# A change to a kernel

A Trainium2 kernel in raw Bass. Each change is traced through the code before it is run; then its result is given, and at the end why.

## The inputs

The reference program's inputs, by name, type and shape:

~~~text
x: float32 [16, 128, 256]
ctx_1024: float32 [16, 128, 256]
g_xattn: float32 [2]
g_ffn: float32 [2]
L0_xattn_Wq: float32 [256, 256]
L0_xattn_bq: float32 [256]
L0_xattn_Wk: float32 [256, 256]
L0_xattn_bk: float32 [256]
L0_xattn_Wv: float32 [256, 256]
L0_xattn_bv: float32 [256]
L0_xattn_Wo: float32 [256, 256]
L0_xattn_bo: float32 [256]
L0_ffn_shared_w1: float32 [512, 256]
L0_ffn_shared_w2: float32 [256, 512]
L0_ffn_expert_w1: float32 [8, 512, 256]
L0_ffn_expert_w2: float32 [8, 256, 512]
L0_ffn_router_w: float32 [8, 256]
L0_ffn_ln_gamma: float32 [256]
L0_ffn_ln_beta: float32 [256]
L1_xattn_gamma_media: float32 [256]
L1_xattn_beta_media: float32 [256]
L1_xattn_gamma_lat: float32 [256]
L1_xattn_beta_lat: float32 [256]
L1_xattn_Wq: float32 [256, 1024]
L1_xattn_bq: float32 [1024]
L1_xattn_Wkv: float32 [256, 2048]
L1_xattn_bkv: float32 [2048]
L1_xattn_Wo: float32 [1024, 256]
L1_xattn_bo: float32 [256]
L1_ffn_proj_w: float32 [8, 256]
L1_ffn_proj_b: float32 [8]
L1_ffn_expert_bias: float32 [8]
L1_ffn_fc1_w: float32 [8, 512, 256]
L1_ffn_fc1_b: float32 [8, 512]
L1_ffn_fc2_w: float32 [8, 256, 512]
L1_ffn_fc2_b: float32 [8, 256]
L1_ffn_sh1_w: float32 [1024, 256]
L1_ffn_sh1_b: float32 [1024]
L1_ffn_sh2_w: float32 [256, 1024]
L1_ffn_sh2_b: float32 [256]
~~~

## The kernel

This version passes the check below. Parts that the changes do not touch are left out, as marked.

~~~python
from contextlib import ExitStack
import concourse.bass as bass
from concourse import mybir
F32 = mybir.dt.float32
F32R = mybir.dt.float32r
BF16 = mybir.dt.bfloat16
I32 = mybir.dt.int32
U32 = mybir.dt.uint32
ALU = mybir.AluOpType
ACT = mybir.ActivationFunctionType
AX = mybir.AxisListType
P = 128
LN_EPS = 1e-5
PARTS3 = ((0, 0), (0, 1), (1, 0))
def at_least(eng, sem, value):
    if isinstance(value, int) and value <= 0:
        return
    eng.wait_ge(sem, value)
# ... lines 19 to 50 left out
        ins = dve.scalar_tensor_tensor(out=v[:, 0:twice], in0=a[:, 0:twice], scalar=LN_EPS, in1=v[:, 0:twice], op0=ALU.mult, op1=ALU.add)
# ... lines 52 to 65 left out
def program(nc, A, out):
    NB, S, D = A["x"].shape
    assert S == P and D == 256
    KD = D // P
    ctx = ExitStack()
    def sb(name, shape, dt=F32, where=ctx, side="left"):
        return where.enter_context(nc.sbuf_tensor(name, shape, dt, side=side))
    def ps(name, shape, dt=F32, where=ctx):
        return where.enter_context(nc.psum_tensor(name, shape, dt))
    def sem(name, where=ctx):
        return where.enter_context(nc.semaphore(name))
    with ctx:
        x_sb = sb("x_sb", [P, NB, D])
# ... lines 79 to 82 left out
        gates = sb("gates", [P, 4])
# ... lines 84 to 88 left out
        g = dict(nc=nc, A=A, sb=sb, ps=ps, sem=sem, NB=NB, D=D, KD=KD, x_sb=x_sb, ctx_sb=ctx_sb, ident=ident,
                 gates=gates, x_mean=x_mean, x_rstd=x_rstd, c_mean=c_mean, c_rstd=c_rstd,
                 x_stats=x_stats, c_stats=c_stats, nt=nt)
        cleared = set()
        with ExitStack() as over, ExitStack() as ahead, ExitStack() as early:
            NE, F, _ = A["L0_ffn_expert_w1"].shape
            KF = F // P
            m0 = dict(w1t=sb("m0_w1t", [P, NE + 1, KD, F], F32R, early), w2t=sb("m0_w2t", [P, NE + 1, KF, D], F32R, early),
# ... lines 97 to 100 left out
                      xg=nc.dram_tensor("m0_sorted", ((NB + NE) * P, D), F32, kind="Internal").ap())
            attention_0(**g, m0=m0, both=(stats[:], mean[:], rstd[:], [t[:] for t in nt2], NB))
            begun = mixture_0(**g, over=over, ahead=ahead, cleared=cleared, m0=m0)
# ... lines 104 to 111 left out
def attention_0(nc, A, sb, ps, sem, NB, D, KD, x_sb, ctx_sb, ident, gates, x_mean, x_rstd, c_mean, c_rstd,
                x_stats, c_stats, nt, m0, both):
    NH = 16
    HD = D // NH
    NG = 4
    NQK, NV = 3, 4
    NE, F = A["L0_ffn_expert_w1"].shape[:2]
    KF = F // P
    NHALF, NRAW = 2 * (NE + 1), 3
    w1t, w2t, s1, s2, ones, zeros, xg = (m0[n] for n in ("w1t", "w2t", "s1", "s2", "ones", "zeros", "xg"))
    with ExitStack() as c:
        W = {n: sb(f"a0_w{n}", [P, KD, D], F32, c) for n in "qkvo"}
        bqk = sb("a0_bqk", [P, 2, KD], F32, c)
        bv, bo = sb("a0_bv", [P, D], F32, c), sb("a0_bo", [P, D], F32, c)
# ... lines 126 to 137 left out
        nmax = sb("a0_nmax", [P, NG, NG], F32, c)
# ... lines 139 to 145 left out
        sums = [sb(f"t_sums{i}", [P, KF], F32, c) for i in range(2)]
# ... lines 147 to 152 left out
        psS = [ps(f"a0_psS{j}", [P, NG, P], F32, c) for j in range(2)]
# ... lines 154 to 166 left out
        def steps(do):
# ... lines 168 to 178 left out
        with nc.Block() as block:
# ... lines 180 to 261 left out
            def _(act):
# ... lines 263 to 287 left out
                def maxima(i):
                    act.wait_ge(s["nmt_done"], i + 1)
                    at_least(act, s["st_done"], 2 * i)
                    act.activation(nmT[:], psX[:, 0, :], ACT.Copy).then_inc(s["nmc_done"], 1)
                def exps(i, ph):
# ... lines 293 to 297 left out
                    ins.then_inc(s["exp_done"], 1)
# ... lines 299 to 306 left out
                def keep(h):
# ... lines 308 to 310 left out
                    act.activation(dst, psQ[:].rearrange("p a m t -> p (a m t)").bitcast(BF16), ACT.Copy).then_inc(s["kept"], 1)
                def keep_scale(h):
                    e = half(h)[0]
                    act.wait_ge(s["spread"], second(h) + 1)
                    act.activation(s2[:, e, :], psX[:, 0:2, :].rearrange("p a t -> p (a t)"), ACT.Copy).then_inc(s["s2_done"], 1)
# ... lines 316 to 334 left out
            def _(dve):
# ... lines 336 to 355 left out
                dve.tensor_copy(sel[:], pick[:, 0, :].unsqueeze(2).to_broadcast([P, NG, P])).then_inc(s["sel_done"], 1)
# ... lines 357 to 360 left out
                dve.tensor_scalar(bo[:], bo[:], gates[:, 0:1], None, ALU.mult).then_inc(s["bo_done"], 1)
                def normed(i):
                    at_least(dve, s["tx_done"], i - 1)
                    dve.tensor_scalar(xn[i % 2][:], x_sb[:, i, :], x_mean[:, i:i + 1], x_rstd[:, i:i + 1],
                                      ALU.subtract, ALU.mult).then_inc(s["xn_done"], 1)
                def values(i):
                    dve.wait_ge(s["v_done"], i + 1)
                    if i == 0:
                        dve.wait_ge(s["zeroed"], 1)
# ... lines 370 to 376 left out
                def maximum(i, ph):
# ... lines 378 to 381 left out
                    ins.then_inc(s["max_done"], 1)
                def split(i):
                    dve.wait_ge(s["max_done"], 2 * i + 2)
                    if i == 0:
                        dve.wait_ge(s["zeroed"], 1)
                    at_least(dve, s["nmt_done"], i)
                    dve.tensor_copy(nmw[:, :, 0:NG], nmax[:]).then_inc(s["nm_hi"], 1)
                    dve.wait_ge(s["nm_hi"], i + 1)
                    dve.tensor_tensor(nmw[:, :, NG:2 * NG], nmax[:], nmw[:, :, 0:NG].bitcast(F32), ALU.subtract).then_inc(s["nm_done"], 1)
                def heads_out(i):
                    dve.wait_ge(s["pv_done"], i + 1)
                    dve.reciprocal(rec[:], psO[:, 1, :, :]).then_inc(s["rec_done"], 1)
# ... lines 394 to 396 left out
                def residual(i):
                    dve.wait_ge(s["y_done"], i + 1)
                    dve.wait_ge(s["resid_done"], i + 1)
                    dve.scalar_tensor_tensor(out=x_sb[:, i, :], in0=psV[:, 1, :], scalar=gates[:, 0:1],
                                             in1=x_sb[:, i, :], op0=ALU.mult, op1=ALU.add).then_inc(s["x_done"], 1)
# ... lines 402 to 404 left out
                def magnitudes(h):
# ... lines 406 to 412 left out
                    dve.tensor_scalar(mag, sums[h % 2][:, 0:rows], 1.0 / width, 1e-5, ALU.mult, ALU.max).then_inc(s["mag_done"], 1)
# ... lines 414 to 458 left out
            def _(pe):
# ... lines 460 to 472 left out
                def value(i):
# ... lines 474 to 480 left out
                    ins.then_inc(s["v_done"], 1)
# ... lines 482 to 525 left out
                def weigh(i):
                    pe.wait_ge(s["exp_done"], 2 * i + 2)
                    pe.wait_ge(s["vs_done"], i + 1)
                    at_least(pe, s["o_done"], i)
                    if i == 0:
                        pe.wait_ge(s["zeroed"], 1)
# ... lines 532 to 600 left out
def mixture_0(nc, A, sb, ps, sem, NB, D, KD, x_sb, ctx_sb, ident, gates, x_mean, x_rstd, c_mean, c_rstd,
# ... lines 602 to 604 left out
    KF = F // P
    NT = NB + NE
# ... lines 607 to 609 left out
    yg = nc.dram_tensor("m0_expert_out", (NT * P, D), F32, kind="Internal").ap()
    n_sb = sb("m0_n", [P, NB, D], F32, over, "right")
    prob = sb("m0_prob", [P, NB], F32, over, "right")
    pos = sb("m0_pos", [P, NB], U32, over, "right")
    NH = A["L1_xattn_bq"].shape[0] // P
    weights = dict(bq=sb("a1_bq", [P, NH], F32, over, "right"), bk=sb("a1_bk", [P, NH], F32, over, "right"),
                   bv=sb("a1_bv", [P, NH], F32, over, "right"), bo=sb("a1_bo", [P, D], F32, over, "right"),
                   gam=sb("a1_gam", [P, 2, D], F32, over, "right"), bet=sb("a1_bet", [P, 2, D], F32, over, "right"))
    with ExitStack() as c:
        owner = sb("m0_owner", [P, NT], I32, c)
# ... lines 620 to 628 stand in the diff
    return dict(n_sb=n_sb, prob=prob, pos=pos, yg=yg, weights=weights, loaded=loaded)
def front_0(nc, sb, ps, sem, NB, NT, D, KD, KF, NE, x_sb, ident, gates, x_stats, x_mean, x_rstd, nt, normed_ahead, n_sb,
            prob, pos, owner, w1t, w2t, s1, s2, gamma, beta, router, ones, upper, xg, scattered, cleared):
    SH, NQ, PAIRS = NE, KF // 2, NB // 2
    SLOTS = 2
    with ExitStack() as c:
        hT = [sb(f"m0_hT{n}", [P, KD, NB, P], F32R, c) for n in ("hi", "lo")]
        g = [sb(f"s0_g{i}", [P, KF, 2 * P], F32, c) for i in range(2)]
        gs = [[sb(f"s0_g{n}{i}", [P, KF, 2 * P], F32R, c) for n in ("hi", "lo")] for i in range(2)]
# ... lines 638 to 640 left out
        logits, shifted, expd, match, hot, rank, tot = (sb(f"r0_{n}", [P, NB, NE], F32, c)
                                                        for n in "logits shifted exp match hot rank tot".split())
# ... lines 643 to 649 left out
        after, nown = sb("r0_after", [P, NT, NE], F32, c), sb("r0_nown", [P, NT], F32, c)
        psN = [ps(f"m0_psN{i}", [P, KD, 2, P], F32, c) for i in range(SLOTS)]
        psH = [[ps(f"s0_psH{i}{q}", [P, 2, 2 * P], F32, c) for q in range(NQ)] for i in range(2)]
        psY = [ps(f"s0_psY{i}", [P, 2, D], F32, c) for i in range(2)]
# ... lines 654 to 661 left out
        with nc.Block() as block:
# ... lines 663 to 735 left out
            def _(act):
                def stage_rows(i):
# ... lines 738 to 745 left out
                    act.activation(hT[0][:, :, pair(i), :], h[i % SLOTS][:], ACT.Copy).then_inc(s["h_hi"], 1)
                def silu(i, b, first=False):
# ... lines 748 to 755 left out
                    for q in range(NQ):
# ... lines 757 to 760 left out
                        act.activation(gs[b][0][:, own, :], g[b][:, own, :], ACT.Copy).then_inc(s["g_hi"], 1)
# ... lines 762 to 766 left out
                act.activation(expd[:], shifted[:], ACT.Exp).then_inc(s["exp_done"], 1)
# ... lines 768 to 771 left out
            def _(dve):
                k = Steps(dve, s["steps"])
                late = slice(normed_ahead, NB)
                norms = (x_stats[:, late, :], x_mean[:, late], x_rstd[:, late], [t[:, late] for t in nt], NB - normed_ahead)
                def row(b):
                    dve.tensor_scalar(n_sb[:, b, :], x_sb[:, b, :], x_mean[:, b:b + 1], x_rstd[:, b:b + 1],
                                      ALU.subtract, ALU.mult).then_inc(s["row_done"], 1)
# ... lines 779 to 782 left out
                def rows_in():
                    steps, ahead = norm_length(1), normed_ahead // 2
# ... lines 785 to 793 left out
                def choose():
# ... lines 795 to 802 left out
                    dve.tensor_tensor(shifted[:], logits[:], by_token(top[:]), ALU.subtract).then_inc(s["shifted_done"], 1)
# ... lines 804 to 824 left out
                def probabilities():
                    dve.wait_ge(s["exp_done"], 1)
# ... lines 827 to 829 left out
                def split(i, b, first=False):
                    for q in range(NQ):
                        own = slice(2 * q, 2 * q + 2)
                        dve.wait_ge(s["g_hi"], i * NQ + q + 1)
                        if not first and q == 0:
                            dve.wait_ge(s["down"], (i - 1) * 2)
                        dve.tensor_tensor(gs[b][1][:, own, :], g[b][:, own, :], gs[b][0][:, own, :].bitcast(F32), ALU.subtract)\
                           .then_inc(s["g_lo"], 1)
                def keep(i):
                    dve.wait_ge(s["added"], i)
                    for j in range(2):
                        dve.wait_ge(s["down"], i * 2 + j + 1)
                        dve.tensor_tensor(y[:, j, :], psY[j][:, 0, :], s2g[:], ALU.mult).then_inc(s["kept"], 1)
                    dve.wait_ge(s["kept"], i * 2 + 2)
                    dve.tensor_tensor(x_sb[:, bass.ds(i * 2, 2), :], x_sb[:, bass.ds(i * 2, 2), :], y, ALU.add).then_inc(s["added"], 1)
# ... lines 845 to 852 left out
                dve.tensor_scalar(s2g[:], s2[:, SH, :], gates[:, 2:3], None, ALU.mult).then_inc(s["s2g"], 1)
# ... lines 854 to 856 left out
                for j in range(2):
                    dve.tensor_tensor(y[:, j, :], psY[j][:, 0, :], s2g[:], ALU.mult).then_inc(s["kept"], 1)
                dve.wait_ge(s["kept"], 2)
                dve.tensor_tensor(x_sb[:, 0:2, :], x_sb[:, 0:2, :], y, ALU.add).then_inc(s["added"], 1)
# ... lines 861 to 870 left out
def expert_tiles(nc, sb, ps, sem, NB, NT, D, KD, KF, SH, s2, s1, w1t, w2t, gamma, beta, ident, owner,
                 xg, yg, scattered, A, weights, loaded):
    F = KF * P
    with ExitStack() as c:
# ... lines 875 to 877 left out
        hs = [[sb(f"e0_h{n}{i}", [P, KD, P], F32R, c) for n in ("hi", "lo")] for i in range(2)]
        u = [sb(f"e0_u{i}", [P, F], F32, c) for i in range(2)]
        g = [sb(f"e0_g{i}", [P, KF, P], F32, c) for i in range(2)]
        gs = [[sb(f"e0_g{n}{i}", [P, KF, P], F32R, c) for n in ("hi", "lo")] for i in range(2)]
# ... lines 882 to 885 left out
        psY = [ps(f"e0_psY{i}", [P, D], F32, c) for i in range(2)]
# ... lines 887 to 890 left out
        def steps(step):
# ... lines 892 to 895 left out
        with nc.Block() as block:
            @block.sync
            def _(sp):
# ... lines 899 to 903 left out
                def store(j):
                    sp.wait_ge(s["y_done"], j + 1)
                    sp.dma_start(yg.rearrange("(t p) d -> t p d", p=P)[j], y[j % 2][:]).then_inc(y_out[j % 2], 16)
                def load_weights(n):
                    NI = A["L1_xattn_Wq"].shape[1]
                    if n < 2:
                        own = slice(n * NI, (n + 1) * NI)
                        sp.dma_start(weights["kv"][:, :, own], A["L1_xattn_Wkv"].rearrange("(k p) n -> p k n", p=P)[:, :, own])\
                          .then_inc(loaded["kv"], 16)
                    elif n == 2:
                        sp.dma_start(weights["q"][:], A["L1_xattn_Wq"].rearrange("(k p) n -> p k n", p=P)).then_inc(loaded["q"], 16)
                    else:
                        sp.dma_start(weights["o"][:], A["L1_xattn_Wo"].rearrange("(h p) n -> p h n", p=P)).then_inc(loaded["o"], 16)
                def load_small():
                    NI = A["L1_xattn_Wq"].shape[1]
# ... lines 919 to 941 left out
            def _(pe):
# ... lines 943 to 949 left out
                def up(j):
                    b = j % 2
                    e = pe.value_load(owner[0:1, j:j + 1], min_val=0, max_val=SH - 1)
                    pe.wait_ge(s["split"], j + 1)
# ... lines 954 to 983 left out
            def _(act):
# ... lines 985 to 992 left out
                def up_out(j):
# ... lines 994 to 996 left out
                    act.activation(u[b][:], psH[b][:], ACT.Copy).then_inc(s["up_out"], 1)
# ... lines 998 to 1014 left out
            def _(dve):
                def split(j):
                    b = j % 2
                    dve.wait_ge(s["scaled"], j + 1)
                    at_least(dve, s["up"], j - 1)
                    k = Steps(dve, s["steps"], j)
                    k.step(dve.tensor_copy(hs[b][0][:], h[b][:]))
                    dve.tensor_tensor(hs[b][1][:], h[b][:], hs[b][0][:].bitcast(F32), ALU.subtract).then_inc(s["split"], 1)
                def split2(j):
# ... lines 1024 to 1028 left out
                    dve.tensor_tensor(gs[b][1][:], g[b][:], gs[b][0][:].bitcast(F32), ALU.subtract).then_inc(s["split2"], 1)
                def out(j):
# ... lines 1031 to 1034 left out
                    dve.tensor_tensor(y[b][:], psY[b][:], s2[:, e, :], ALU.mult).then_inc(s["y_done"], 1)
# ... lines 1036 to 1047 left out
def attention_1(nc, A, sb, ps, sem, NB, D, KD, x_sb, ctx_sb, ident, gates, x_mean, x_rstd, c_mean, c_rstd,
                x_stats, c_stats, nt, ahead, cleared, begun, m1, m):
    DH = 128
    NI = A["L1_xattn_Wq"].shape[1]
    NH = NI // DH
    PAIRS = NB // 2
    scale = float(DH) ** -0.5
    with ExitStack() as c:
        wq, wk = ([w[:, n, :].rearrange("p (k n) -> p k n", k=KD) for n in range(2)] for w in (m["w1"], m["w2"]))
        nw = [sb(f"a1_nw{n}", [P, KD, NH, D], F32R, c) for n in ("hi", "lo")]
        bq, bk, bv, bo, gam, bet = (begun["weights"][n] for n in "bq bk bv bo gam bet".split())
        centred = sb("a1_centred", [P, 2, D], F32, c)
# ... lines 1060 to 1066 stand in the diff
            dve.wait_ge(gathered[i], 16)
            dve.scalar_tensor_tensor(out=x_sb[:, i, :], in0=results[:, i, :], scalar=prob[:, i:i + 1],
                                     in1=x_sb[:, i, :], op0=ALU.mult, op1=ALU.add).then_inc(combined, 1)
        def norm(dve, b, n, centre, normed):
            for m_, (src, mean) in enumerate(((ctx_sb, c_mean), (x_sb, x_mean))):
                ins = dve.scalar_tensor_tensor(out=centred[:, m_, :], in0=src[:, b, :], scalar=mean[:, b:b + 1],
                                               in1=gam[:, m_, :], op0=ALU.subtract, op1=ALU.mult)
            ins.then_inc(centre, 1)
            dve.wait_ge(centre, n)
            for m_, rstd in enumerate((c_rstd, x_rstd)):
                ins = dve.scalar_tensor_tensor(out=kv[b % 2][:, m_, :], in0=centred[:, m_, :], scalar=rstd[:, b:b + 1],
                                               in1=bet[:, m_, :], op0=ALU.mult, op1=ALU.add)
            ins.then_inc(normed, 1)
            dve.wait_ge(normed, n)
        with ExitStack() as r:
            rawq, rawkv, rawo = (begun["weights"][n] for n in ("q", "kv", "o"))
# ... lines 1083 to 1091 stand in the diff
            with nc.Block() as block:
                @block.sync
                def _(sp):
                    sp.wait_ge(small_in, 128)
                @block.tensor
                def _(pe):
                    pe.wait_ge(kv_in, 32)
                    for j in range(NH // 2):
                        at_least(pe, s["v_done"], j - 1)
                        for t in range(2):
                            for a in range(KD):
                                cols = slice(NI + (2 * j + t) * DH, NI + (2 * j + t + 1) * DH)
# ... lines 1104 to 1120 stand in the diff
                    act.activation(flat(wq[0]), flat(rawq[:]), ACT.Copy, scale=scale).then_inc(s["q_hi"], 1)
                    act.wait_ge(kv_in, 32)
                    act.activation(wk[0], rawkv[:, :, 0:NI], ACT.Copy).then_inc(s["k_hi"], 1)
# ... lines 1124 to 1144 stand in the diff
                                             op0=ALU.mult, op1=ALU.subtract)
                    dve.wait_ge(s["k_hi"], 1)
                    dve.tensor_tensor(wk[1], rawkv[:, :, 0:NI], wk[0].bitcast(F32), ALU.subtract)
                    for i in range(READY):
                        combine(dve, i, s["combined"])
                    for i in range(READY):
                        dve.wait_ge(s["combined"], i + 1)
                        ins = dve.bn_stats(x_stats[:, i, :], x_sb[:, i, :])
                    ins.then_inc(s["stats_done"], 1)
                    dve.wait_ge(s["stats_done"], 1)
                    ready = (x_stats[:, 0:READY, :], x_mean[:, 0:READY], x_rstd[:, 0:READY], [t[:, 0:READY] for t in nt], 0)
                    for n in range(norm_length(0)):
                        k.step(norm_step(dve, n, *ready))
# ... lines 1158 to 1183 stand in the diff
        psU = [ps(f"a1_psU{i}", [P, KD, 2 * P], F32, c) for i in range(2)]
# ... lines 1185 to 1192 stand in the diff
        NORM_AT, TURN_AT, TOKENS_AT = {0: 0, 2: 1}, {3: 0, 5: 1}, {4: 0, 6: 1}
        def coming(n, table):
            h, pair = n % NH, n // NH + 1
            return 2 * pair + table[h] if h in table and n < NU and pair < PAIRS else None
        def turned_before(n):
            return 2 + sum(coming(m, TURN_AT) is not None for m in range(min(n, NU)))
        with nc.Block() as block:
            @block.sync
            def _(sp):
                with nc.allow_non_contiguous_dma(reason="a few hundred small parameters"):
                    for dst, src in ((m["b1"][:], A["L1_ffn_sh1_b"].rearrange("(k p) -> p k", p=P)),
                                     (m["b2s"][:], A["L1_ffn_sh2_b"].partition_broadcast(P)),
                                     (m["proj"][:], A["proj_T"].rearrange("(k p) e -> p k e", p=P)),
                                     (m["pb"][:], A["L1_ffn_proj_b"].partition_broadcast(P)),
                                     (m["eb"][:], A["L1_ffn_expert_bias"].partition_broadcast(P))):
                        sp.dma_start(dst, src).then_inc(s["m1_in"], 16)
                RT = 2 * NB // NE
# ... lines 1210 to 1217 stand in the diff
                sp.wait_ge(s["zeroed"], NE * 16)
                sp.wait_ge(s["m1_in"], 80)
            @block.tensor
            def _(pe):
                def turn_kv(b, probs_turned):
                    at_least(pe, s["normed"], b - 1)
                    at_least(pe, s["kv_lo"], b)
                    at_least(pe, s["pt_lo"], probs_turned)
                    for a in range(KD):
                        for m in range(2):
                            ins = pe.transpose(psT[:, a, m, :], kv[b % 2][:, m, a * P:(a + 1) * P], ident[:])
# ... lines 1229 to 1263 left out
                def weigh(ch):
                    gr, b = divmod(ch, 2)
                    pair = gr // (NH // 2)
                    pe.wait_ge(s["pt_lo"], 2 * gr + 2)
                    pe.wait_ge(s["tok_lo"], 2 * pair + b + 1)
                    at_least(pe, s["u_lo"], ch - 1)
                    for f in range(KD):
                        for m, (kt, (x, y)) in enumerate([(kt, xy) for kt in range(2) for xy in PARTS3]):
                            ins = pe.matmul(psU[b][:, f, :], tok[pair % 2][x][:, b, kt, f * P:(f + 1) * P],
                                            pT[gr % 2][y][:, b, kt, :, :].rearrange("p h t -> p (h t)"),
                                            start=(m == 0), stop=(m == 5))
                    ins.then_inc(s["u_done"], 1)
                def output(ch):
                    gr, b = divmod(ch, 2)
                    pair, j = divmod(gr, NH // 2)
# ... lines 1279 to 1284 stand in the diff
                                first = j == 0 and b == 0 and hh == 0 and f == 0 and (x, y) == PARTS3[0]
                                last = j == NH // 2 - 1 and hh == 1 and f == KD - 1 and (x, y) == PARTS3[2]
# ... lines 1287 to 1301 stand in the diff
                        output(n - LAG_Y)
                    if 0 <= n - LAG_U < NCH:
                        weigh(n - LAG_U)
                    if 0 <= n - LAG_T < NU:
                        turn(n - LAG_T, turned_before(n + 1))
            @block.scalar
            def _(act):
                def stage_kv(b):
                    pair, bb = divmod(b, 2)
                    act.wait_ge(s["kv_turned"], b + 1)
                    at_least(act, s["q_done"], (pair - 1) * NH)
                    act.activation(kvT[pair % 2][0][:, :, bb, :, :].rearrange("p a m t -> p a (m t)"),
                                   psT[:].rearrange("p a m t -> p a (m t)"), ACT.Copy).then_inc(s["kv_hi"], 1)
                def stage_tokens(b):
                    pair, bb = divmod(b, 2)
                    at_least(act, s["normed"], b - 1)
                    at_least(act, s["u_done"], (pair - 1) * NH)
                    act.activation(tok[pair % 2][0][:, bb, :, :], kv[b % 2][:], ACT.Copy).then_inc(s["tok_hi"], 1)
                def keys(n):
                    act.wait_ge(s["k_done"], n + 1)
                    at_least(act, s["s_done"], n - 1)
                    act.activation(k_[n % 2][0][:], psK[:], ACT.Identity, bias=bk[:, n % NH:n % NH + 1]).then_inc(s["k_hi"], 1)
                def queries(n):
                    act.wait_ge(s["q_done"], n + 1)
                    act.activation(q[n % 2][0][:], psQ[:], ACT.Identity, bias=bq[:, n % NH:n % NH + 1]).then_inc(s["q_hi"], 1)
                def exps(n):
# ... lines 1328 to 1335 stand in the diff
                    at_least(act, s["u_done"], 2 * gr - 2)
                    act.activation(pT[gr % 2][0][:, :, :, hh, :], psT[:], ACT.Copy).then_inc(s["pt_hi"], 1)
                def weigh(ch):
                    act.wait_ge(s["u_done"], ch + 1)
                    at_least(act, s["y_done"], ch - 1)
                    act.activation(u[ch % 2][0][:], psU[ch % 2][:], ACT.Copy).then_inc(s["u_hi"], 1)
                def round_weights(w):
# ... lines 1343 to 1357 stand in the diff
                        stage_kv(coming(n, TURN_AT))
                    if 0 <= n - LAG_U < NCH:
                        weigh(n - LAG_U)
                    if 0 <= n - LAG_T < NU:
                        turn(n - LAG_T)
                    if 0 <= n - NU - 1 < 2:
                        round_weights(n - NU - 1)
            @block.gpsimd
            def _(pool):
                recycle(nc, pool, cleared)
                pool.memset(m["ones"][:], 1.0).then_inc(s["m1_const"], 1)
                pool.wait_ge(s["m1_const"], 1)
# ... lines 1370 to 1382 stand in the diff
                    dve.wait_ge(s["kv_turned"], b - 1)
                    dve.wait_ge(s["tok_lo"], b - 1)
                    if b >= READY:
                        dve.wait_ge(s["links"], norm_length(0) * (1 if b < SOON else 2))
                    norm(dve, b, b - 1, s["centred"], s["normed"])
                def stage_kv(b):
# ... lines 1389 to 1391 left out
                    dve.tensor_tensor(lanes(kvT[pair % 2][1][:, :, bb, :, :]), lanes(psT[:]),
                                      lanes(kvT[pair % 2][0][:, :, bb, :, :]).bitcast(F32), ALU.subtract).then_inc(s["kv_lo"], 1)
                def keys(n):
                    dve.wait_ge(s["k_hi"], n + 1)
                    dve.scalar_tensor_tensor(out=k_[n % 2][1][:], in0=psK[:], scalar=bk[:, n % NH:n % NH + 1],
                                             in1=k_[n % 2][0][:].bitcast(F32), op0=ALU.add, op1=ALU.subtract).then_inc(s["k_lo"], 1)
                def queries(n):
                    dve.wait_ge(s["q_hi"], n + 1)
                    dve.scalar_tensor_tensor(out=q[n % 2][1][:], in0=psQ[:], scalar=bq[:, n % NH:n % NH + 1],
# ... lines 1401 to 1413 stand in the diff
                    dve.wait_ge(s["pt_hi"], n + 1)
                    dve.tensor_tensor(pT[gr % 2][1][:, :, :, hh, :], psT[:], pT[gr % 2][0][:, :, :, hh, :].bitcast(F32),
                                      ALU.subtract).then_inc(s["pt_lo"], 1)
                def weigh(ch):
                    dve.wait_ge(s["u_hi"], ch + 1)
                    dve.tensor_tensor(u[ch % 2][1][:], psU[ch % 2][:], u[ch % 2][0][:].bitcast(F32), ALU.subtract).then_inc(s["u_lo"], 1)
                def residual(pair):
                    dve.wait_ge(s["y_done"], (pair + 1) * NH)
                    dve.wait_ge(s["resid"], 2 * pair + 2)
                    own = x_sb[:, 2 * pair:2 * pair + 2, :]
                    dve.scalar_tensor_tensor(out=own, in0=psY[:], scalar=gates[:, 1:2], in1=own,
                                             op0=ALU.mult, op1=ALU.add).then_inc(s["x_done"], 1)
                def statistics(pair):
                    dve.wait_ge(s["x_done"], pair + 1)
                    for b in (2 * pair, 2 * pair + 1):
                        ins = dve.bn_stats(x_stats[:, b, :], x_sb[:, b, :])
                    ins.then_inc(s["stats_done"], 1)
                def lower_weights(w):
# ... lines 1432 to 1438 stand in the diff
                    dve.bn_stats(x_stats[:, b, :], x_sb[:, b, :]).then_inc(s["entered"], 1)
                def entry_link(part, n):
                    own, done = (slice(READY, SOON), SOON - READY) if part == 0 else (slice(SOON, NB), NB - READY)
                    if n == 0:
                        dve.wait_ge(s["entered"], done)
                    at_least(dve, s["links"], part * norm_length(0) + n)
                    norm_step(dve, n, x_stats[:, own, :], x_mean[:, own], x_rstd[:, own], [t[:, own] for t in nt], 0).then_inc(s["links"], 1)
                DONE = NB - 2
                before = (x_stats[:, 0:DONE, :], x_mean[:, 0:DONE], x_rstd[:, 0:DONE], [t[:, 0:DONE] for t in nt], 0)
                def chain(n):
                    if n == 0:
                        dve.wait_ge(s["stats_done"], PAIRS - 1)
                    else:
                        dve.wait_ge(s["chain"], n)
                    norm_step(dve, n, *before).then_inc(s["chain"], 1)
# ... lines 1454 to 1468 stand in the diff
                        stage_kv(coming(n, TURN_AT))
                    if 0 <= n - LAG_S < NU:
                        normalize(n - LAG_S)
                    if 0 <= n - LAG_U < NCH:
                        weigh(n - LAG_U)
                    if 0 <= n - LAG_T < NU:
                        turn(n - LAG_T)
                    if n >= NH + LAG_Y - 1 and (n - LAG_Y + 1) % NH == 0:
                        residual((n - LAG_Y + 1) // NH - 1)
                        statistics((n - LAG_Y + 1) // NH - 1)
                    if 1 <= n < 1 + SOON - READY:
                        enter(READY + n - 1)
                    elif SOON <= n < NB:
# ... lines 1482 to 1494 left out
                dve.wait_ge(s["m1_in"], 80)
                dve.tensor_scalar(m["b2s"][:], m["b2s"][:], gates[:, 3:4], None, ALU.mult)
def sorted_tokens(nc, A, NB, D):
    NE = A["fc1_T"].shape[0]
    NTOK = NB * P
    CAP = -(-(-(-NTOK * 2 // NE) * 5) // 4)
    return dict(NE=NE, CAP=CAP, xr=nc.dram_tensor("m1_tokens", (NTOK, D), F32, kind="Internal").ap(),
                yg=nc.dram_tensor("m1_results", (2 * NTOK + NE * CAP, D), F32, kind="Internal").ap())
def feed_forward_1(nc, A, sb, ps, sem, NB, D, KD, x_sb, ident, gates, x_stats, x_mean, x_rstd, nt, m1, m, out):
    NE, CAP, xr, yg = (m1[n] for n in ("NE", "CAP", "xr", "yg"))
    F, KS = A["fc1_T"].shape[2], A["sh1_T"].shape[1] // P
    NTOK, NSLOT = NB * P, NE * CAP
    PAIRS, NQ, KF, NT, HALF = NB // 2, KS // 2, F // P, CAP // P, CAP // 2
    NC, NG, NY = 2 * KF, 4, 4
    assert CAP % P == 0 and HALF <= 512 and KD * F == KF * D and NQ == NG
    rows_sb, b2s, ones, upper, b1, proj, pb, eb = (m[n] for n in ("rows", "b2s", "ones", "upper", "b1", "proj", "pb", "eb"))
    with ExitStack() as c:
# ... lines 1512 to 1553 left out
        psY = [ps(f"f1_psY{i}", [P, 2, D], F32, c) for i in range(2)]
# ... lines 1555 to 1580 left out
        LAST, SLOTS = NB - 2, 3
        BESIDE = (6, 9, 12)
        banks = (psX[0][:, 0:D], psX[1][:, 0:D], psY[1][:, 0, :])
        psN = lambda i: banks[i % SLOTS].rearrange("p (a t) -> p a t", a=KD)
# ... lines 1585 to 1615 left out
        with nc.Block() as block:
            @block.sync
            def _(sp):
# ... lines 1619 to 1652 left out
                for j in range(GROUPS):
                    own = slice(j * PG, (j + 1) * PG)
                    sp.wait_ge(s["combined"], NB + (j + 1) * PG)
                    sp.dma_start(out[own].rearrange("b p d -> p b d"), x_sb[:, own, :]).then_inc(s["out_done"], 16)
# ... lines 1657 to 1772 left out
            def _(act):
                def gelu(i, q):
# ... lines 1775 to 1782 left out
                    act.activation(gs[i % 2][0][:, 2 * q:2 * q + 2, :], g[q % 2], ACT.Copy).then_inc(s["g_hi"], 1)
                def w1_hi(e):
                    act.wait_ge(w1_in[e % 2], e // 2 * 16 + 16)
                    at_least(act, s["xup"], (e - 1) * NC)
                    act.activation(xw1[e % 2][0], flat(raw1[e % 2]), ACT.Copy).then_inc(s["w1_hi"], 1)
                def w2_hi(e):
                    act.wait_ge(w2_in[e % 2], e // 2 * 16 + 16)
                    at_least(act, s["xdown"], (e - 1) * NT)
                    act.activation(xw2[e % 2][0], flat(raw2[e % 2]), ACT.Copy).then_inc(s["w2_hi"], 1)
                def turn(e, t):
# ... lines 1793 to 1795 left out
                    act.activation(xT[e % 2][0][:, :, t * P:(t + 1) * P], psX[n % 2][:, 0:KD * P].rearrange("p (a t) -> p a t", a=KD),
                                   ACT.Copy).then_inc(s["xt_hi"], 1)
                def xgelu(e, k):
# ... lines 1799 to 1801 left out
                    act.activation(xg_[n % NG], psH[k % NG][:, 0:HALF], ACT.Gelu, bias=xb1[:, e, f:f + 1]).then_inc(s["xgelu"], 1)
# ... lines 1803 to 1846 left out
            def _(pool):
                def gather(e, t):
                    if t == 0:
                        at_least(pool, s["turned"], (e - 1) * NT)
                    pool.indirect_dma_start(xin[e % 2][:, t, :], None, xr, bass.IndirectOffsetOnAxis(ap=comes[:, e * NT + t:e * NT + t + 1], axis=0))\
                        .then_inc(x_in[e % 2][t], 16)
# ... lines 1853 to 1881 left out
            def _(dve):
                k = Steps(dve, s["steps"])
                def split(i, q):
                    dve.wait_ge(s["g_hi"], i * NQ + q + 1)
                    dve.tensor_tensor(gs[i % 2][1][:, 2 * q:2 * q + 2, :], g[q % 2], gs[i % 2][0][:, 2 * q:2 * q + 2, :].bitcast(F32),
                                      ALU.subtract).then_inc(s["g_lo"], 1)
# ... lines 1888 to 1897 left out
                def rows_in():
                    steps = norm_length(0)
# ... lines 1900 to 2073 left out
                def bias(i):
# ... lines 2075 to 2142 left out
    A = {k[3:]: nc.dram_tensor(k, v.shape, mybir.dt.from_np(v.dtype), kind="ExternalInput").ap() for k, v in arrays.items()}
# ... lines 2144 to 2146 left out
~~~

## The check

Each version is built for the chip and then run in the instruction-level simulator with its race detector on. The run must end, and the outputs must be finite and agree with the reference within bounds. A version can fail by a data race, a semaphore race, a deadlock, NaN or inf, wrong values, a read of memory that it has not written, or a refusal by the build. The simulator fills memory that was never written with NaN and refuses most reads of bytes that still belong to an earlier tile. The race detector takes semaphore waits and drains, with what follows from them, as order. Queue order serves between TensorE's matmuls and transposes, except in the row-tile case below; on another engine it does not order a compute instruction's write after an earlier compute instruction's read, whatever the distance. It also counts as data races, when nothing orders them, two engines on one PSUM bank and 32-partition quadrant, reads included; two matmuls from different row tiles of one tiling mode into one bank and quadrant; and two Pool instructions in which different Q7 cores both read or both write the same 16 partitions, the cores being counted from each operand's start partition. A wait on an engine's compute instruction covers its earlier compute instructions. Most reads of SBUF or PSUM bytes last written under another tensor's name are refused, padding included.

## Change 1, to the kernel above

~~~diff
--- before.py
+++ after.py
@@ -620,9 +620,9 @@
         scattered = [sem(f"m0_scattered{i}") for i in range(2)]
         front_0(nc, sb, ps, sem, NB, NT, D, KD, KF, NE, x_sb, ident, gates, x_stats, x_mean, x_rstd, nt, NB - 3, n_sb,
                 prob, pos, owner, w1t, w2t, s1, s2, gamma, beta, router, ones, upper, xg, scattered, cleared)
+        weights.update(o=sb("a1_rawo", [P, A["L1_xattn_Wo"].shape[0] // P, D], F32, over, "right"))
         weights.update(q=sb("a1_rawq", [P, KD, A["L1_xattn_Wq"].shape[1]], F32, ahead, "right"),
-                       kv=sb("a1_rawkv", [P, KD, A["L1_xattn_Wkv"].shape[1]], F32, ahead, "right"),
-                       o=sb("a1_rawo", [P, A["L1_xattn_Wo"].shape[0] // P, D], F32, ahead, "right"))
+                       kv=sb("a1_rawkv", [P, KD, A["L1_xattn_Wkv"].shape[1]], F32, ahead, "right"))
         loaded = {n: sem(f"a1w_{n}_in", ahead) for n in ("q", "kv", "o", "small")}
         expert_tiles(nc, sb, ps, sem, NB, NT, D, KD, KF, SH, s2, s1, w1t, w2t, gamma, beta, ident, owner,
                      xg, yg, scattered, A, weights, loaded)
@@ -1060,7 +1060,7 @@
         kv = [sb(f"a1_kv{i}", [P, 2, D], F32, c) for i in range(2)]
         results, prob, pos, made = (begun[n] for n in ("n_sb", "prob", "pos", "yg"))
         gathered = [sem(f"e0_gathered{i}") for i in range(NB)]
-        READY = 4
+        READY, SOON = 4, 8
         def gather(pool, i):
             pool.indirect_dma_start(results[:, i, :], None, made, bass.IndirectOffsetOnAxis(ap=pos[:, i:i + 1], axis=0)).then_inc(gathered[i], 16)
         def combine(dve, i, combined):
@@ -1083,9 +1083,7 @@
             vT = sb("a1_vT", [P, NH, D], F32, r)
             bvw = sb("a1_bvw", [P, NH, P], F32, r)
             psW = [ps(f"a1_psW{i}", [P, 2, D], F32, r) for i in range(2)]
-            psN = [ps(f"a1_psN{i}", [P, KD, D], F32, r) for i in range(3)]
-            psB = ps("a1_psB", [P, D], F32, r)
-            names = "q_hi k_hi steps combined stats_done bv_wide v_turned v_done n_done n_hi n_lo b_done b_sum centred normed".split()
+            names = "q_hi k_hi steps combined stats_done v_turned v_done centred normed".split()
             s = {n: sem(f"a1w_{n}", r) for n in names}
             q_in, kv_in, o_in, small_in = (begun["loaded"][n] for n in ("q", "kv", "o", "small"))
             flat = lambda t: t.rearrange("p a n -> p (a n)")
@@ -1104,17 +1102,6 @@
                                 ins = pe.transpose(psW[j % 2][:, t, a * P:(a + 1) * P], rawkv[:, a, cols], ident[:])
                         ins.then_inc(s["v_turned"], 1)
                     pe.wait_ge(o_in, 16)
-                    for h in range(NH):
-                        if h % 2 == 0:
-                            pe.wait_ge(s["v_done"], h // 2 + 1)
-                        at_least(pe, s["n_lo"], h - 2)
-                        for a in range(KD):
-                            ins = pe.matmul(psN[h % 3][:, a, :], vT[:, h, a * P:(a + 1) * P], rawo[:, h, :], start=True, stop=True)
-                        ins.then_inc(s["n_done"], 1)
-                    pe.wait_ge(s["bv_wide"], 1)
-                    for h in range(NH):
-                        ins = pe.matmul(psB[:], bvw[:, h, :], rawo[:, h, :], start=(h == 0), stop=(h == NH - 1))
-                    ins.then_inc(s["b_done"], 1)
                 @block.scalar
                 def _(act):
                     act.wait_ge(q_in, 16)
@@ -1124,21 +1111,12 @@
                     for j in range(NH // 2):
                         act.wait_ge(s["v_turned"], j + 1)
                         act.activation(vT[:, 2 * j:2 * j + 2, :], psW[j % 2][:], ACT.Copy).then_inc(s["v_done"], 1)
-                    for h in range(NH):
-                        act.wait_ge(s["n_done"], h + 1)
-                        act.activation(nw[0][:, :, h, :], psN[h % 3][:], ACT.Copy).then_inc(s["n_hi"], 1)
                 @block.gpsimd
                 def _(pool):
-                    for i in range(NB):
+                    for i in range(SOON):
                         gather(pool, i)
-                    pool.wait_ge(small_in, 128)
-                    pool.tensor_copy(bvw[:], bv[:].unsqueeze(2).to_broadcast([P, NH, P])).then_inc(s["bv_wide"], 1)
                 @block.vector
                 def _(dve):
-                    def product(h):
-                        dve.wait_ge(s["n_hi"], h + 1)
-                        dve.tensor_tensor(nw[1][:, :, h, :], psN[h % 3][:], nw[0][:, :, h, :].bitcast(F32), ALU.subtract)\
-                           .then_inc(s["n_lo"], 1)
                     k = Steps(dve, s["steps"])
                     dve.wait_ge(s["q_hi"], 1)
                     dve.scalar_tensor_tensor(out=flat(wq[1]), in0=flat(rawq[:]), scalar=scale, in1=flat(wq[0]).bitcast(F32),
@@ -1158,26 +1136,24 @@
                     dve.wait_ge(small_in, 128)
                     for b in range(2):
                         norm(dve, b, b + 1, s["centred"], s["normed"])
-                    for h in range(NH):
-                        product(h)
                     dve.tensor_scalar(bq[:], bq[:], scale, None, ALU.mult)
-                    dve.wait_ge(s["b_done"], 1)
-                    dve.tensor_tensor(bo[:], psB[:], bo[:], ALU.add).then_inc(s["b_sum"], 1)
-                    dve.wait_ge(s["b_sum"], 1)
-                    dve.tensor_scalar(bo[:], bo[:], gates[:, 1:2], None, ALU.mult)
         ahead.close()
         raw = [results[:].rearrange("p b d -> p (b d)")[:, n * KD * NI:(n + 1) * KD * NI] for n in range(2)]
         NE, yg = m1["NE"], m1["yg"]
-        zeros = sb("a1_zeros", [P, D], F32, c)
-        tok = [[sb(f"a1_tok{n}{i}", [P, 2, 2, D], F32R, c) for n in ("hi", "lo")] for i in range(2)]
-        kvT = [[sb(f"a1_kvT{n}{i}", [P, KD, 2, 2, P], F32R, c) for n in ("hi", "lo")] for i in range(2)]
+        tok, kvT = [None, None], [None, None]
+        for i in (1, 0):
+            tok[i] = [sb(f"a1_tok{n}{i}", [P, 2, 2, D], F32R, c) for n in ("hi", "lo")]
+            kvT[i] = [sb(f"a1_kvT{n}{i}", [P, KD, 2, 2, P], F32R, c) for n in ("hi", "lo")]
+        zeros = sb("a1_zeros", [P, D // 2], F32, c)
         q = [[sb(f"a1_q{n}{i}", [P, 2, P], F32R, c) for n in ("hi", "lo")] for i in range(2)]
         k_ = [[sb(f"a1_k{n}{i}", [P, 2, 2 * P], F32R, c) for n in ("hi", "lo")] for i in range(2)]
         probs = [sb(f"a1_probs{i}", [P, 2, 2 * P], F32, c) for i in range(2)]
         pT = [[sb(f"a1_pT{n}{i}", [P, 2, 2, 2, P], F32R, c) for n in ("hi", "lo")] for i in range(2)]
         u = [[sb(f"a1_u{n}{i}", [P, KD, 2 * P], F32R, c) for n in ("hi", "lo")] for i in range(2)]
         NU = PAIRS * NH
-        nmax, sums, rsum = (sb(f"a1_{n}", [P, NU, 2], F32, c) for n in ("nmax", "sums", "rsum"))
+        NM = 2
+        softmax = sb("a1_softmax", [P, 3, NM, 2], F32, c)
+        nmax, sums, rsum = (softmax[:, n] for n in range(3))
         psK, psQ = ps("a1_psK", [P, 2, 2 * P], F32, c), ps("a1_psQ", [P, 2, P], F32, c)
         psS = [ps(f"a1_psS{i}", [P, 2, 2 * P], F32, c) for i in range(2)]
         psT = ps("a1_psT", [P, 2, 2, P], F32, c)
@@ -1185,8 +1161,12 @@
         psY = ps("a1_psY", [P, 2, D], F32, c)
         names = ("centred normed resid kv_turned kv_hi kv_lo tok_hi tok_lo k_done k_hi k_lo q_done q_hi q_lo s_done max_done "
                  "exp_done rsum_done p_done t_done pt_hi pt_lo u_done u_hi u_lo y_done x_done const_done zeroed w1_in w2_in w_hi "
-                 "m1_in m1_const stats_done chain combined entered links").split()
+                 "m1_in m1_const stats_done chain combined entered links bv_wide n_done n_hi n_lo b_done b_sum").split()
         s = {n: sem(f"a1_{n}", c) for n in names}
+        psN = [t[:] for t in psU] + [psY[:]]
+        psB = psY[:, 0, :]
+        PER_UNIT = 2
+        rawo = begun["weights"]["o"]
         LAG_S, LAG_T, LAG_U, LAG_Y = 1, 2, 4, 5
         NCH = NU
         UNITS = NU + LAG_Y
@@ -1210,8 +1190,8 @@
                 sp.wait_ge(s["const_done"], 1)
                 for e in range(NE):
                     sp.wait_ge(s["k_done"], e * NU // NE + 1)
-                    sp.dma_start(yg[e * RT * P:(e + 1) * RT * P].rearrange("(t p) d -> p t d", p=P),
-                                 zeros[:].unsqueeze(1).to_broadcast([P, RT, D])).then_inc(s["zeroed"], 16)
+                    sp.dma_start(yg[e * RT * P:(e + 1) * RT * P].rearrange("(p t) (n d) -> p (t n) d", p=P, n=2),
+                                 zeros[:].unsqueeze(1).to_broadcast([P, 2 * RT, D // 2])).then_inc(s["zeroed"], 16)
                 sp.wait_ge(s["combined"], NB - READY)
                 sp.dma_start(raw[0].rearrange("p (k f) -> p k f", k=KD), A["sh1_T"].rearrange("(k p) f -> p k f", p=P)).then_inc(s["w1_in"], 16)
                 sp.dma_start(raw[1].rearrange("p (k d) -> p k d", d=D), A["sh2_T"].rearrange("(k p) d -> p k d", p=P)).then_inc(s["w2_in"], 16)
@@ -1279,6 +1259,8 @@
                     pe.wait_ge(s["u_lo"], ch + 1)
                     if j == 0 and b == 0:
                         at_least(pe, s["x_done"], pair)
+                    if ch == 0:
+                        pe.wait_ge(s["b_sum"], 1)
                     for hh in range(2):
                         for f in range(KD):
                             for x, y in PARTS3:
@@ -1287,15 +1269,33 @@
                                 ins = pe.matmul(psY[:, b, :], u[ch % 2][x][:, f, hh * P:(hh + 1) * P], nw[y][:, f, 2 * j + hh, :],
                                                 start=first, stop=last, skip_group_check=True)
                     ins.then_inc(s["y_done"], 1)
+                def product(h):
+                    at_least(pe, s["n_lo"], h - 2)
+                    for a in range(KD):
+                        ins = pe.matmul(psN[h % 3][:, a, :], vT[:, h, a * P:(a + 1) * P], rawo[:, h, :], start=True, stop=True)
+                    ins.then_inc(s["n_done"], 1)
+                def values_bias():
+                    pe.wait_ge(s["bv_wide"], 1)
+                    pe.wait_ge(s["n_lo"], NH - 2)
+                    for h in range(NH):
+                        ins = pe.matmul(psB, bvw[:, h, :], rawo[:, h, :], start=(h == 0), stop=(h == NH - 1))
+                    ins.then_inc(s["b_done"], 1)
                 turn_kv(0, 0)
                 turn_kv(1, 0)
                 for n in range(UNITS):
                     if n < NU:
                         keys(n)
+                    if n * PER_UNIT < NH:
+                        product(n * PER_UNIT)
                     if 0 <= n - LAG_S < NU:
                         score(n - LAG_S)
                     if n < NU:
                         queries(n)
+                    if n * PER_UNIT < NH:
+                        product(n * PER_UNIT + 1)
+                    if n * PER_UNIT == NH:
+                        values_bias()
+                        pe.wait_ge(s["n_lo"], NH)
                     if coming(n, TURN_AT) is not None:
                         turn_kv(coming(n, TURN_AT), n - LAG_T)
                     if 0 <= n - LAG_Y < NCH:
@@ -1328,8 +1328,8 @@
                     act.wait_ge(s["max_done"], n + 1)
                     at_least(act, s["t_done"], n - 1)
                     for b in range(2):
-                        act.activation(probs[n % 2][:, b, :], psS[n % 2][:, b, :], ACT.Exp, bias=nmax[:, n, b:b + 1],
-                                       accum_out=sums[:, n, b:b + 1]).then_inc(s["exp_done"], 1)
+                        act.activation(probs[n % 2][:, b, :], psS[n % 2][:, b, :], ACT.Exp, bias=nmax[:, n % NM, b:b + 1],
+                                       accum_out=sums[:, n % NM, b:b + 1]).then_inc(s["exp_done"], 1)
                 def turn(n):
                     gr, hh = divmod(n, 2)
                     act.wait_ge(s["t_done"], n + 1)
@@ -1343,15 +1343,22 @@
                     act.wait_ge(s["w1_in" if w == 0 else "w2_in"], 16)
                     act.wait_ge(s["q_done"], NU)
                     act.activation(m["w1" if w == 0 else "w2"][:, 0, :], raw[w], ACT.Copy).then_inc(s["w_hi"], 1)
+                def product(h):
+                    act.wait_ge(s["n_done"], h + 1)
+                    act.activation(nw[0][:, :, h, :], psN[h % 3], ACT.Copy).then_inc(s["n_hi"], 1)
                 for b in range(2):
                     stage_kv(b)
                     stage_tokens(b)
                 for n in range(UNITS):
                     if n < NU:
                         keys(n)
+                        if n * PER_UNIT < NH:
+                            product(n * PER_UNIT)
                         queries(n)
                     if 0 <= n - LAG_S < NU:
                         exps(n - LAG_S)
+                    if n * PER_UNIT < NH:
+                        product(n * PER_UNIT + 1)
                     if coming(n, TOKENS_AT) is not None:
                         stage_tokens(coming(n, TOKENS_AT))
                     if coming(n, TURN_AT) is not None:
@@ -1370,13 +1377,22 @@
                 pool.affine_select(out=m["upper"][:], in_=m["ones"][:], compare_op=ALU.is_gt, fill=0.0, base=0,
                                    pattern=[[1, P]], channel_multiplier=-1).then_inc(s["m1_const"], 1)
                 pool.memset(zeros[:], 0.0).then_inc(s["const_done"], 1)
-                for b in range(NB):
+                pool.tensor_copy(bvw[:], bv[:].unsqueeze(2).to_broadcast([P, NH, P])).then_inc(s["bv_wide"], 1)
+                def lower_tokens(b):
                     pair, bb = divmod(b, 2)
-                    at_least(pool, s["normed"], b - 1)
-                    pool.tensor_tensor(x_sb[:, b, :], x_sb[:, b, :], bo[:], ALU.add).then_inc(s["resid"], 1)
                     pool.wait_ge(s["tok_hi"], b + 1)
                     pool.tensor_tensor(tok[pair % 2][1][:, bb, :, :], kv[b % 2][:], tok[pair % 2][0][:, bb, :, :].bitcast(F32),
                                        ALU.subtract).then_inc(s["tok_lo"], 1)
+                lower_tokens(0)
+                lower_tokens(1)
+                for i in range(SOON, NB):
+                    gather(pool, i)
+                pool.wait_ge(s["b_sum"], 2)
+                for b in range(NB):
+                    at_least(pool, s["normed"], b - 1)
+                    pool.tensor_tensor(x_sb[:, b, :], x_sb[:, b, :], bo[:], ALU.add).then_inc(s["resid"], 1)
+                    if b >= 2:
+                        lower_tokens(b)
             @block.vector
             def _(dve):
                 def later_norm(b):
@@ -1401,13 +1417,13 @@
                                              in1=q[n % 2][0][:].bitcast(F32), op0=ALU.add, op1=ALU.subtract).then_inc(s["q_lo"], 1)
                 def maximum(n):
                     dve.wait_ge(s["s_done"], n + 1)
-                    dve.tensor_reduce(nmax[:, n, :], psS[n % 2][:], AX.X, ALU.max, negate=True).then_inc(s["max_done"], 1)
+                    dve.tensor_reduce(nmax[:, n % NM, :], psS[n % 2][:], AX.X, ALU.max, negate=True).then_inc(s["max_done"], 1)
                 def normalize(n):
                     dve.wait_ge(s["exp_done"], 2 * n + 2)
-                    dve.reciprocal(rsum[:, n, :], sums[:, n, :]).then_inc(s["rsum_done"], 1)
+                    dve.reciprocal(rsum[:, n % NM, :], sums[:, n % NM, :]).then_inc(s["rsum_done"], 1)
                     dve.wait_ge(s["rsum_done"], n + 1)
                     for b in range(2):
-                        ins = dve.tensor_scalar(probs[n % 2][:, b, :], probs[n % 2][:, b, :], rsum[:, n, b:b + 1], None, ALU.mult)
+                        ins = dve.tensor_scalar(probs[n % 2][:, b, :], probs[n % 2][:, b, :], rsum[:, n % NM, b:b + 1], None, ALU.mult)
                     ins.then_inc(s["p_done"], 1)
                 def turn(n):
                     gr, hh = divmod(n, 2)
@@ -1432,7 +1448,6 @@
                     dve.wait_ge(s["w_hi"], w + 1)
                     own = m["w1" if w == 0 else "w2"]
                     dve.tensor_tensor(own[:, 1, :], raw[w], own[:, 0, :].bitcast(F32), ALU.subtract)
-                SOON = 8
                 def enter(b):
                     combine(dve, b, s["combined"])
                     dve.wait_ge(s["combined"], b - READY + 1)
@@ -1454,15 +1469,30 @@
                 def row(b):
                     dve.wait_ge(s["chain"], norm_length(0))
                     dve.tensor_scalar(m["rows"][:, b, 0:D], x_sb[:, b, :], x_mean[:, b:b + 1], x_rstd[:, b:b + 1], ALU.subtract, ALU.mult)
+                def product(h):
+                    dve.wait_ge(s["n_hi"], h + 1)
+                    dve.tensor_tensor(nw[1][:, :, h, :], psN[h % 3], nw[0][:, :, h, :].bitcast(F32), ALU.subtract)\
+                       .then_inc(s["n_lo"], 1)
+                def sum_bias():
+                    dve.wait_ge(s["b_done"], 1)
+                    dve.tensor_tensor(bo[:], psB, bo[:], ALU.add).then_inc(s["b_sum"], 1)
+                    dve.wait_ge(s["b_sum"], 1)
+                    dve.tensor_scalar(bo[:], bo[:], gates[:, 1:2], None, ALU.mult).then_inc(s["b_sum"], 1)
                 stage_kv(0)
                 stage_kv(1)
                 for n in range(UNITS):
                     if n < NU:
                         keys(n)
+                    if n * PER_UNIT < NH:
+                        product(n * PER_UNIT)
                     if 0 <= n - LAG_S < NU:
                         maximum(n - LAG_S)
                     if n < NU:
                         queries(n)
+                    if n * PER_UNIT < NH:
+                        product(n * PER_UNIT + 1)
+                    if n * PER_UNIT == NH:
+                        sum_bias()
                     if coming(n, NORM_AT) is not None:
                         later_norm(coming(n, NORM_AT))
                     if coming(n, TURN_AT) is not None:
~~~

### Trace

1. Hunks in order.
- mixture_0: `a1_rawo` moves from `ahead` to `over`, right side, below rawq and rawkv.
- attention_1 head: `READY, SOON = 4, 8`.
- First block: the old psN, psB and their semaphores go. The per-head matmuls, copies, subtractions and bias sum go. Pool gathers only 0 to 7 and no longer writes `bvw`.
- Allocations after `r`: tok[1], kvT[1], tok[0], kvT[0], then zeros halved to D//2. nmax, sums and rsum become NM=2 slots of `softmax`.
- Second block names: psN = psU[0], psU[1], psY; psB = psY[:, 0, :]; rawo is taken from begun.
- SP: the zeroing DMA has a new pattern.
- PE: `product`, `values_bias`, waits on n_lo and b_sum.
- Act: `product`, slot indices. Pool: the bvw copy, `lower_tokens`, gathers 8 to NB-1, a wait on b_sum.
- DVE: slot indices, `product`, `sum_bias`.

2. NH. The new table keys (6 in TOKENS_AT) need NH > 6. Products run in units with 2n < NH, and psU must be free before weigh(0) at unit 4, which fits NH = 8. D = 256 and KD = 2.

3. rawo. It is allocated before q and kv on the right, so `ahead.close()` leaves it alive. It is loaded under its own name, and PE in the first block still has `pe.wait_ge(o_in, 16)`. The second block can read it.

4. vT and bvw. Both are still opened with `r`, vT first, yet `product` and `values_bias` use them after `r` has closed. Bytes from the top of the left side at that point:
- vT [P, 8, 256] F32: 0 to 8191. bvw [P, 8, 128] F32: 8192 to 12287.
- After `r`, the first left allocations in `c` are tok hi1 [P,2,2,256], 4096 B: 0 to 4095; tok lo1: 4096 to 8191; kvT hi1 [P,2,2,2,128], 4096 B: 8192 to 12287; kvT lo1 up to 16383.
So vT lies under tok[1] and bvw exactly under kvT hi1. The order `for i in (1, 0)` makes this overlay with pair 1's buffers; the question is whether they are written before the last read.

5. vT against tok[1]. Act `stage_tokens(2)` comes at n = 4 (TOKENS_AT 4:0, pair 1). Before it, at n = 3, Act ran `product(7)` with `act.wait_ge(s["n_done"], 8)`, which covers all PE reads of vT. Pool's tok lo1 write waits `tok_hi` >= 3. That overlay is closed.

6. bvw against kvT hi1. Writer: Pool `tensor_copy(bvw...)` at the block's start. Reader: PE `values_bias()` when n * 2 == 8, so n = 4. Overwriter: Act `stage_kv(coming(n, TURN_AT))`. At n = 3, coming gives 2*1 + 0 = 2, so pair = 1, bb = 0, and it writes `kvT[1][0][:, :, 0, :, :]`. Its waits are kv_turned >= 3 and q_done >= 0 (none); nothing on b_done. PE issues turn_kv(2) at n = 3, one unit before values_bias.

7. Which bytes: a = 0 covers offsets 0 to 1023 of kvT hi1, and a = 1 covers 2048 to 3071. At 512 B per head these are bvw heads 0, 1, 4 and 5. values_bias reads all heads.

8. Race, or an ordered bad read? PE at n = 3 ends with `turn(1, turned_before(4))`, and turned_before(4) = 2 + 1 = 3. The body of turn is left out; turn_kv and turn share psT, so that argument reads as the kv_lo count, >= 3. DVE's kv_lo increment reads kvT hi1 under `.bitcast(F32)`, after Act's write. PE then reaches values_bias with the kvT write already done. The Act write against Pool's bvw write: turn_kv(2) waits normed >= 1, and DVE's norm(2) first waits `tok_lo` >= 1, a later Pool instruction than the copy. Both pairs are ordered, so the read of bvw meets bytes last written under kvT hi1's name. That is a refused read rather than a race. Were the unseen wait absent, it would be an unordered pair instead.

9. Could the program stop before that? values_bias needs bv_wide (Pool, no wait before it) and n_lo >= 6. DVE product(5) is at n = 2. later_norm(3) at n = 2 needs tok_lo >= 2, given by lower_tokens(1) before Pool's b_sum wait. No cycle precedes n = 4.

10. PSUM slots. product(3) reuses psU[0] and waits n_lo >= 1, which is head 0's subtraction. psY is last used by head 5, and `pe.wait_ge(s["n_lo"], NH - 2)` = 6 covers it. Before weigh(0) comes n_lo >= 8. output(0) waits b_sum >= 1. Each product fills one 2 KiB bank (2 × 256 fp32), and the two start matmuls accumulate nothing across each other, so the cleared bits that the Trainium skill's PSUM page describes do no harm.

11. Softmax slots. Before `maximum(n)`, DVE has run normalize(n-1) with exp_done >= 2n, covering exps(n-2)'s reads of nmax. For rsum, p_done, t_done, then Act's t_done >= n-1 and exp_done bring the order back to DVE. Two slots suffice.

12. Pool's bvw copy reads bv; DVE waits small_in >= 128 in the first block. Both operands are in SBUF, legal for Pool. The zeroing pattern names rows as (p t) and halves as n: the same bytes, zero everywhere.

13. Weighing: the overlay of bvw by kvT hi1 is met at PE unit 4, on every schedule where turn waits for kv_lo. The forecast is a read of bytes that belong to another tensor. A race report is the runner-up, if the left-out wait differs.

Verdict before the run: it reads memory that it has not written, or goes out of bounds (chance of passing: 8 in 100).

### Result

The version read memory that it had not written, or went out of bounds.

~~~text
RuntimeError: Attempt to read data for sbuf tensor a1_bvw (id: 160) accessed memory that's potentially conflicting with
  - a1_kvThi1 (line 72, 
~~~

## Trying a fix

Steps 4, 6 and 8 found it: `a1_bvw`, named as read, lies under `a1_kvThi1`, named as owner; the cut message gives no offsets. The repair here is to put `stage_kv(2)` after `values_bias()`. Moving key 3 of `TURN_AT` to 4 does so without extra SBUF.

~~~diff
--- before.py
+++ after.py
@@ -1171,5 +1171,5 @@
         NCH = NU
         UNITS = NU + LAG_Y
-        NORM_AT, TURN_AT, TOKENS_AT = {0: 0, 2: 1}, {3: 0, 5: 1}, {4: 0, 6: 1}
+        NORM_AT, TURN_AT, TOKENS_AT = {0: 0, 2: 1}, {4: 0, 5: 1}, {4: 0, 6: 1}
         def coming(n, table):
             h, pair = n % NH, n // NH + 1
~~~

In unit 4 PE issues `values_bias()` before `turn_kv(2, 2)`, and Act's first write to `kvT[1][0]` waits for `kv_turned` 3, which covers those reads. All three engines and `turned_before` use the same table, so the psT counts move together. `norm(4)` at unit 8 still finds three turns, and keys of pair 1 start at unit 8. The remaining risk is a left-out wait or a later fault that this read hid. Chance of passing: 84 in 100.

The patched version passed the check.

The run confirms that the patched order passes, and no later fault showed. It was not run on a chip. The patch cures the fault: the bias matmuls now come before the turn that frees Act's write. It gives up one unit of lead for the first turn of every later pair. Opening `bvw` in `c` is another place, if 4096 B are free. That the psT counts move together rests on left-out bodies.

## Why change 1 failed

The deciding rule comes from the check: most reads of bytes last written under another tensor's name are refused. Before the change every read of `bvw` stood in the first block, inside stack `r`, so nothing allocated after `r` could be written first.

A chip would be harmed too (not run): staged key data would replace part of the bias operand, so `bo` would be wrong.

The trace in hindsight. The forecast was right. Steps 6 to 8 decided it: the overlay, the unguarded Act write at n = 3, and the read at n = 4.

Step 9 is false in "Pool, no wait before it": `pool.wait_ge(s["m1_const"], 1)` stands before the bvw copy. It is met by Pool's own memset, so no cycle follows.

Step 2 calls the table keys new, which is false: `NORM_AT`, `TURN_AT` and `TOKENS_AT` stand in the kernel above and the change leaves them as they were. Step 2 also infers NH = 8 rather than reading it. Step 8 rests on the left-out body of `turn` for the `kv_lo` wait, and step 11 on PE's unprinted `p_done` wait. The result settles the doubt between a refused read and a race report: the checker named the read of `a1_bvw` against `a1_kvThi1`. The patched version passed with only the unit of the first turn moved, which bears out the order found in step 6.

To carry over. When work moves past the close of the stack that holds its operand, find which later allocations lie over those bytes. Then check that the first write over each of those bytes is ordered after the operand's last read of it: by a wait on that read, or, for a compute read, on a later compute instruction of the reader's engine, as in the patch, or by what follows from other waits and drains.
